# A change to a kernel

A Trainium2 kernel in Tile for eight cores. Each change is traced through the code before it is run; then its result is given, and at the end why.

## The inputs

From the reference program:

~~~python
kernel_name = 'mk_adaln_d1_jaxref_r8_82b141'
~~~

The reference program's inputs, by name, type and shape, before any split over the cores:

~~~text
L0_attn_hidden_states: bfloat16 [1, 1024, 512]
L0_attn_q_weight: bfloat16 [512, 512]
L0_attn_q_scale: bfloat16 [512]
L0_attn_k_weight: bfloat16 [128, 512]
L0_attn_k_scale: bfloat16 [128]
L0_attn_v_weight: bfloat16 [128, 512]
L0_attn_v_scale: bfloat16 [128]
L0_attn_o_weight: bfloat16 [512, 512]
L0_attn_o_scale: bfloat16 [512]
L0_ffn_gate_w: bfloat16 [16, 512]
L0_ffn_w_gate_up: bfloat16 [16, 256, 512]
L0_ffn_w_down: bfloat16 [16, 512, 128]
L0_ffn_shared_w_gate_up: bfloat16 [1024, 512]
L0_ffn_shared_w_down: bfloat16 [512, 512]
L0_c: bfloat16 [1, 512]
L0_wmod: bfloat16 [512, 3072]
~~~

## The kernel

This version passes the check below. Lines that stand in the diff are not repeated here, as marked.

~~~python
from concourse import mybir
import concourse.bass as bass
from concourse.masks import make_identity
CORES = ("core_a", "core_b", "hbm")
def input_shard_spec():
    return {
        "L0_attn_hidden_states": (None, CORES, None),
        "L0_attn_o_weight": (CORES, None),
        "L0_attn_o_scale": (CORES,),
        "L0_ffn_w_gate_up": (CORES, None, None),
# ... lines 11 to 16 stand in the diff
    bf, f32 = mybir.dt.bfloat16, mybir.dt.float32
    ACT = mybir.ActivationFunctionType
    ALU = mybir.AluOpType
    AX = mybir.AxisListType
    G8 = [list(range(8))]
    x_d = ins["L0_attn_hidden_states"]
    out_d = outs[0]
    V, S, P, T, D = nc.vector, nc.scalar, nc.gpsimd, nc.tensor, nc.sync
    from contextlib import ExitStack
    es = ExitStack()
    with es:
        pool = es.enter_context(tc.sbuf_pool(name="sb", bufs=1))
        ps = es.enter_context(tc.psum_pool(name="ps", bufs=1))
        def sb(name, shape, dt=bf, tag=None):
# ... lines 31 to 70 stand in the diff
        wdn = sb("wdn", [128, 8, 128])
# ... lines 72 to 382 stand in the diff
            T.matmul(lg[:], src[:, i % 4, :], gT[:, i % 4, :], start=(i == 0), stop=(i == 7))
        lgs = sb("lgs", [128, 16], f32)
        m8 = sb("m8", [128, 8], f32)
        V.tensor_copy(lgs[:], lg[:])
        V.max(m8[:], lgs[:])
        nm = sb("nm", [128, 1], f32)
        V.tensor_scalar(nm[:], m8[:, 0:1], -1.0, None, op0=ALU.mult)
        ex = sb("ex", [128, 16], f32)
        S.activation(ex[:], lgs[:], ACT.Exp, bias=nm[:])
        e8 = sb("e8", [128, 8], f32)
        V.max(e8[:], ex[:])
        den = sb("den", [128, 1], f32)
        V.tensor_tensor(den[:], e8[:, 0:1], e8[:, 1:2], op=ALU.add)
        V.reciprocal(den[:], den[:])
        rep = sb("rep", [128, 16], f32)
        V.memset(e8[:, 2:8], -2.0)
        V.match_replace(rep[:], e8[:], ex[:], -1.0)
        comb = sb("comb", [128, 16], f32)
        V.scalar_tensor_tensor(comb[:], rep[:], 0.0, ex[:], op0=ALU.max, op1=ALU.subtract)
        V.tensor_scalar(comb[:], comb[:], den[:], -1.0, op0=ALU.mult, op1=ALU.mult)
        cps = psum("misc", [16, 128], name="cps")
        T.transpose(cps[:], comb[:], idf[:])
        cTb = sb("cTb", [16, 128])
        V.tensor_copy(cTb[:], cps[:])
        f_ps = psum("pv", [128, 512], name="f_ps")
        nmm = 0
        for q in range(5):
            g_ps = psum("tA", [128, 4, 128], name="g_ps")
            u_ps = psum("tB", [128, 4, 128], name="u_ps")
            for k in range(4):
                for u, dst in ((0, g_ps), (1, u_ps)):
                    for c in range(4):
                        if q < 4:
                            e = 4 * q + k
                            o = ((e % 2) * 4 + c) * 256 + u * 128
                            w = p2all[:, e // 2, o:o + 128]
                        else:
                            o = 2048 + c * 128
                            w = p2all[:, u * 4 + k, o:o + 128]
                        T.matmul(dst[:, k, :], w, h2h[:, c, :], start=(c == 0), stop=(c == 3))
            tg = wk2.tile([128, 4, 128], f32, name="tg", bufs=2)
            w1 = wk2.tile([128, 4, 128], f32, name="w1", bufs=2)
            S.activation(tg[:], g_ps[:], ACT.Tanh, scale=0.5)
            V.scalar_tensor_tensor(w1[:], tg[:], 1.0, g_ps[:], op0=ALU.add, op1=ALU.mult)
            act = wk2.tile([128, 4, 128], bf, name="act")
            if q < 4:
                cb_ps = psum("sA", [128, 4, 128], name="cb_ps")
                for k in range(4):
                    T.matmul(cb_ps[:, k, :], sel[:, 4 * q + k, :], cTb[:], start=True, stop=True)
                V.tensor_tensor(w1[:], w1[:], u_ps[:], op=ALU.mult)
                V.tensor_tensor(act[:], w1[:], cb_ps[:], op=ALU.mult)
            else:
                V.scalar_tensor_tensor(act[:], w1[:], 0.5, u_ps[:], op0=ALU.mult, op1=ALU.mult)
            for k in range(4):
                if q < 4:
                    e = 4 * q + k
                    w = p3all[:, e // 2, (e % 2) * 512:(e % 2 + 1) * 512]
                else:
# ... lines 441 to 450 stand in the diff
~~~

## The check

Each version is built for the chip and then run in the instruction-level simulator with its race detector on. The run must end, and the outputs must be finite and agree with the reference within bounds. A version can fail by a data race, a semaphore race, a deadlock, NaN or inf, wrong values, a read of memory that it has not written, or a refusal by the build. The simulator fills memory that was never written with NaN and refuses most reads of bytes that still belong to an earlier tile. Tile gives a tile its slot at its first write; tiles of one tag take their slots in the order in which the code first writes them, while other ready work may be reordered; a deadlock over slots is found when the kernel is built.

## Change 1, to the kernel above

~~~diff
--- before.py
+++ after.py
@@ -11,6 +11,7 @@
         "L0_ffn_w_down": (CORES, None, None),
         "L0_ffn_shared_w_gate_up": (CORES, None),
         "L0_ffn_shared_w_down": (CORES, None),
+        "L0_wmod": (None, CORES),
     }
 def kernel(tc, ins, outs):
     nc = tc.nc
@@ -31,40 +32,216 @@
             return pool.tile(shape, dt, name=name, tag=tag or name)
         def psum(tag, shape, dt=f32, name=None):
             return ps.tile(shape, dt, name=name or ("ps_" + tag), tag=tag)
-        kall = sb("kall", [128, 8, 4, 128])
+        kall = [sb("kall%d" % i, [128, 8, 128]) for i in range(4)]
         vall = sb("vall", [128, 8, 8, 33])
-        modall = sb("modall", [128, 8, 5, 64], f32)
-        p1all = sb("p1all", [128, 8, 256])
+        modall = sb("modall", [128, 8, 3], f32)
+        p1all = sb("p1all", [128, 8, 384])
         p2all = sb("p2all", [128, 8, 2560])
         p3all = sb("p3all", [128, 8, 1280])
         oall = sb("oall", [128, 2, 8, 256])
         cc = es.enter_context(tc.collective(
-            replica_groups=G8, sems=8,
-            shared_outs=[kall[:], vall[:], modall[:], p1all[:], p2all[:], p3all[:], oall[:]]))
+            replica_groups=G8, sems=11,
+            shared_outs=[k_[:] for k_ in kall] + [vall[:], modall[:], p1all[:], p2all[:], p3all[:], oall[:]]))
+        nsend = [0]
+        def gather(dst, src, pat="R p f -> S p R f"):
+            i = nsend[0]
+            nsend[0] += 1
+            n = cc.remote_dma_broadcast_einops(dst, src, remote_sem=cc.sems[i], repeat=pat)
+            cc.wait_inc(cc.sems[i], n, acquire=[dst])
         es_early = ExitStack()
         early = es_early.enter_context(tc.sbuf_pool(name="early", bufs=1))
         def eb(name, shape, dt=bf):
             return early.tile(shape, dt, name=name)
+        ET = mybir.EngineType
+        es_m = ExitStack()
+        es_m.enter_context(tc.manual_schedule(engines={ET.PE, ET.Activation, ET.DVE, ET.Pool, ET.SP}))
         x = sb("x", [128, 512])
         wk = eb("wk", [128, 512])
         wv = eb("wv", [128, 512])
         wq = eb("wq", [128, 4, 512])
-        wm = eb("wm", [128, 4, 1024])
+        wm = eb("wm", [128, 4, 384])
         cT = eb("cT", [128, 4])
         qsc = eb("qsc", [128, 4])
         ksc = eb("ksc", [128, 1])
         vsc = eb("vsc", [128, 128])
-        wmod = ins["L0_wmod"]
         D.dma_start(out=x[:], in_=x_d[0])
-        S.dma_start(out=cT[:], in_=ins["L0_c"][0].rearrange("(p j) -> p j", j=4))
-        S.dma_start(out=wk[:], in_=ins["L0_attn_k_weight"][:, :])
-        wmv = wmod[:, :].rearrange("(p j) n -> p j n", j=4)
-        D.dma_start(out=wm[:], in_=wmv[:, :, 0:1024])
-        S.dma_start(out=ksc[:], in_=ins["L0_attn_k_scale"][:].unsqueeze(1))
+        D.dma_start(out=cT[:], in_=ins["L0_c"][0].rearrange("(p j) -> p j", j=4))
+        D.dma_start(out=wm[:], in_=ins["L0_wmod"][:, :].rearrange("(p j) n -> p j n", j=4))
+        D.dma_start(out=wk[:], in_=ins["L0_attn_k_weight"][:, :])
+        D.dma_start(out=ksc[:], in_=ins["L0_attn_k_scale"][:].unsqueeze(1))
+        wqv = ins["L0_attn_q_weight"][:, :].rearrange("(b p) h -> p b h", p=128)
+        D.dma_start(out=wq[:, 0], in_=wqv[:, 0])
+        D.dma_start(out=qsc[:], in_=ins["L0_attn_q_scale"][:].rearrange("(b p) -> p b", p=128))
         D.dma_start(out=wv[:], in_=ins["L0_attn_v_weight"][:, :])
-        S.dma_start(out=wq[:], in_=ins["L0_attn_q_weight"][:, :].rearrange("(b p) h -> p b h", p=128))
         D.dma_start(out=vsc[:], in_=ins["L0_attn_v_scale"][:].partition_broadcast(128))
-        S.dma_start(out=qsc[:], in_=ins["L0_attn_q_scale"][:].rearrange("(b p) -> p b", p=128))
+        D.dma_start(out=wq[:, 1:4], in_=wqv[:, 1:4])
+        idf = sb("idf", [128, 128], f32)
+        idb = sb("idb", [128, 128])
+        ones = sb("ones", [128, 128])
+        onesf = sb("onesf", [128, 128], f32)
+        nhalf = sb("nhalf", [128, 1], f32)
+        mone = sb("mone", [128, 2], f32)
+        zrow = sb("zrow", [128, 66])
+        sel = sb("sel", [16, 16, 128])
+        EKh = sb("EKh", [128, 4, 128])
+        EKl = sb("EKl", [128, 4, 128])
+        EQh = sb("EQh", [128, 4, 128])
+        EQl = sb("EQl", [128, 4, 128])
+        M = [sb("M%d" % i, [128, 128]) for i in range(4)]
+        vsrc = sb("vsrc", [128, 8, 33])
+        cT_dummy = sb("dummy", [128, 1], f32)
+        make_identity(nc, idf[:])
+        V.memset(nhalf[:], -0.5)
+        S.activation(cT_dummy[:], nhalf[:], ACT.Tanh)
+        V.memset(ones[:], 1.0)
+        V.memset(onesf[:], 1.0)
+        V.memset(mone[:], -1.0)
+        V.memset(zrow[:], 0.0)
+        for e in (EKh, EKl, EQh, EQl):
+            V.memset(e[:], 0.0)
+        for m_ in M:
+            V.memset(m_[:], 0.0)
+        V.memset(vsrc[:], 1.0)
+        V.tensor_copy(idb[:], idf[:])
+        idk = idb[:].rearrange("k (p g d) -> k p g d", p=4, g=2)
+        idq = idb[:].rearrange("k (g r d) -> k r g d", g=2, r=4)
+        def rows(e, o):
+            return e[:].rearrange("k p (g s) -> k p g s", g=2)[:, :, :, o:o + 16]
+        def ln_stats(src, name):
+            st = sb(name + "st", [128, 6], f32)
+            ag = sb(name + "ag", [128, 2], f32)
+            ve = sb(name + "ve", [128, 1], f32)
+            rs = sb(name + "rs", [128, 1], f32)
+            V.bn_stats(st[:], src)
+            V.bn_aggr(ag[:], st[:])
+            V.tensor_scalar(ve[:], ag[:, 1:2], 1e-5, None, op0=ALU.add)
+            P.tensor_tensor(rs[:], ve[:], nhalf[:], op=ALU.pow)
+            return ag, rs
+        ag1, rs1 = ln_stats(x[:], "ln1")
+        cf = eb("cf", [128, 4], f32)
+        th = eb("th", [128, 4], f32)
+        sc = eb("sc", [128, 4], f32)
+        sc2 = eb("sc2", [128, 4, 2])
+        S.activation(th[:], cT[:], ACT.Tanh, scale=0.5)
+        V.tensor_scalar(cf[:], cT[:], 0.5, None, op0=ALU.mult)
+        V.scalar_tensor_tensor(sc[:], th[:], 1.0, cf[:], op0=ALU.add, op1=ALU.mult)
+        V.tensor_copy(sc2[:, :, 0], sc[:])
+        V.tensor_tensor(sc2[:, :, 1], sc[:], sc2[:, :, 0], op=ALU.subtract)
+        mps = psum("misc", [128, 3, 2], name="mps")
+        for b in range(3):
+            for j in range(4):
+                T.matmul(mps[:, b, :], wm[:, j, b * 128:(b + 1) * 128], sc2[:, j, :], start=(j == 0), stop=(j == 3))
+        modo = sb("modo", [128, 3], f32)
+        n1 = sb("n1", [128, 512], f32, "lnn")
+        V.tensor_scalar(n1[:], x[:], ag1[:, 0:1], rs1[:], op0=ALU.subtract, op1=ALU.mult)
+        V.tensor_reduce(modo[:], mps[:], axis=AX.X, op=ALU.add)
+        gather(modall[:], modo[:])
+        modT = modall[:].rearrange("p r b -> p (r b)")
+        pk = psum("tA", [128, 4, 128], bf, name="pk")
+        for c in range(4):
+            T.transpose(pk[:, c, :], wk[:, c * 128:(c + 1) * 128], idb[:])
+        wkT = eb("wkT", [128, 4, 128])
+        S.activation(wkT[:], pk[:], ACT.Sign)
+        ssum = eb("ssum", [128, 5], f32)
+        ck = eb("ck", [128, 1], f32)
+        cq = eb("cq", [128, 4], f32)
+        V.tensor_reduce(ssum[:, 4:5], wk[:], axis=AX.X, op=ALU.add, apply_absolute_value=True)
+        V.tensor_scalar(ck[:], ssum[:, 4:5], 1.0 / 512, 1e-8, op0=ALU.mult, op1=ALU.max)
+        V.tensor_tensor(ck[:], ck[:], ksc[:], op=ALU.mult)
+        V.tensor_copy(rows(EKh, 0), idk)
+        V.tensor_copy(rows(EKh, 16), idk)
+        V.tensor_copy(rows(EKl, 32), idk)
+        kbias = sb("kbias", [128, 1], f32)
+        V.tensor_tensor(kbias[:], idf[:, 48:49], idf[:, 112:113], op=ALU.add)
+        def to_hT(n, name, scale, shift, tag):
+            pt = psum(tag, [128, 4, 128], f32, name=name + "pt")
+            h32 = sb(name + "h32", [128, 4, 128], f32, "h32")
+            hh = sb(name + "hh", [128, 4, 128])
+            hl = sb(name + "hl", [128, 4, 128])
+            for c in range(4):
+                T.transpose(pt[:, c, :], n[:, c * 128:(c + 1) * 128], idf[:])
+            for c in range(4):
+                S.activation(h32[:, c, :], pt[:, c, :], ACT.Identity, bias=shift[c], scale=scale[c])
+                V.tensor_scalar(hh[:, c, :], pt[:, c, :], scale[c], shift[c], op0=ALU.mult, op1=ALU.add)
+            for c in range(4):
+                P.tensor_tensor(hl[:, c, :], h32[:, c, :], hh[:, c, :], op=ALU.subtract)
+            return hh, hl
+        ca1 = sb("ca1", [128, 4], f32)
+        V.tensor_scalar(ca1[:], modT[:, 4:8], 1.0, None, op0=ALU.add)
+        hh, hl = to_hT(n1, "h1", [ca1[:, c:c + 1] for c in range(4)], [modT[:, c:c + 1] for c in range(4)], "pv")
+        def proj(dst, lhs, rhs):
+            for i in range(8):
+                T.matmul(dst, lhs(i), rhs(i), start=(i == 0), stop=(i == 7))
+        def hsrc(i):
+            return (hh, hl)[i // 4][:, i % 4, :]
+        kps = psum("sA", [128, 128], name="kps")
+        proj(kps[:], lambda i: wkT[:, i % 4, :], hsrc)
+        k32 = eb("k32", [128, 128], f32)
+        khi = eb("khi", [128, 128])
+        klo = eb("klo", [128, 128])
+        S.activation(k32[:], kps[:], ACT.Identity, scale=ck[:])
+        V.tensor_scalar(khi[:], kps[:], ck[:], None, op0=ALU.mult)
+        V.tensor_tensor(klo[:], k32[:], khi[:], op=ALU.subtract)
+        ksrc = sb("ksrc", [128, 4, 128])
+        kse = psum("sB", [128, 4, 128], name="kse")
+        for p_ in range(4):
+            T.matmul(kse[:, p_, :], EKh[:, p_, :], khi[:], start=True, stop=False)
+            T.matmul(kse[:, p_, :], EKl[:, p_, :], klo[:], start=False, stop=True)
+        S.activation(ksrc[:, 0], kse[:, 0], ACT.Identity, bias=kbias[:])
+        gather(kall[0][:], ksrc[:, 0])
+        S.activation(ksrc[:, 1:4], kse[:, 1:4], ACT.Identity, bias=kbias[:])
+        for p_ in range(1, 4):
+            gather(kall[p_][:], ksrc[:, p_])
+        wqT = eb("wqT", [128, 4, 4, 128])
+        q32 = eb("q32", [128, 4, 128], f32)
+        qhi = sb("qhi", [128, 4, 128])
+        qlo = sb("qlo", [128, 4, 128])
+        qsel = sb("qsel", [128, 4, 4, 128])
+        V.tensor_copy(rows(EQh, 0), idq)
+        V.tensor_copy(rows(EQh, 32), idq)
+        V.tensor_copy(rows(EQl, 16), idq)
+        def q_block(b):
+            V.tensor_reduce(ssum[:, b:b + 1], wq[:, b], axis=AX.X, op=ALU.add, apply_absolute_value=True)
+            V.tensor_scalar(cq[:, b:b + 1], ssum[:, b:b + 1], 1.0 / 512, 1e-8, op0=ALU.mult, op1=ALU.max)
+            V.scalar_tensor_tensor(cq[:, b:b + 1], cq[:, b:b + 1], 0.25, qsc[:, b:b + 1], op0=ALU.mult, op1=ALU.mult)
+            pq = psum("tB" if b % 2 == 0 else "tA", [128, 4, 128], bf, name="pq%d" % b)
+            for c in range(4):
+                T.transpose(pq[:, c, :], wq[:, b, c * 128:(c + 1) * 128], idb[:])
+            S.activation(wqT[:, b], pq[:], ACT.Sign)
+            qps = psum("misc", [128, 128], name="qps%d" % b)
+            proj(qps[:], lambda i: wqT[:, b, i % 4, :], hsrc)
+            S.activation(q32[:, b], qps[:], ACT.Identity, scale=cq[:, b:b + 1])
+            V.tensor_scalar(qhi[:, b], qps[:], cq[:, b:b + 1], None, op0=ALU.mult)
+            V.tensor_tensor(qlo[:, b], q32[:, b], qhi[:, b], op=ALU.subtract)
+            qse = psum("pv", [128, 4, 128], name="qse%d" % b)
+            for r in range(4):
+                T.matmul(qse[:, r, :], EQh[:, r, :], qhi[:, b], start=True, stop=False)
+                T.matmul(qse[:, r, :], EQl[:, r, :], qlo[:, b], start=False, stop=True)
+            S.copy(qsel[:, b], qse[:])
+        q_block(0)
+        pvv = psum("tA", [128, 4, 128], bf, name="pvv")
+        for c in range(4):
+            T.transpose(pvv[:, c, :], wv[:, c * 128:(c + 1) * 128], idb[:])
+        wvT = eb("wvT", [128, 4, 128])
+        wvA = eb("wvA", [128, 4, 128])
+        S.activation(wvT[:], pvv[:], ACT.Sign)
+        S.activation(wvA[:], pvv[:], ACT.Abs)
+        sv = psum("misc", [128, 128], name="sv")
+        for c in range(4):
+            T.matmul(sv[:], ones[:], wvA[:, c, :], start=(c == 0), stop=(c == 3))
+        cv = eb("cv", [128, 128], f32)
+        V.tensor_scalar(cv[:], sv[:], 1.0 / 512, 1e-8, op0=ALU.mult, op1=ALU.max)
+        V.tensor_tensor(cv[:], cv[:], vsc[:], op=ALU.mult)
+        vps = psum("sA", [128, 128], name="vps")
+        proj(vps[:], hsrc, lambda i: wvT[:, i % 4, :])
+        v32 = eb("v32", [128, 128], f32)
+        V.tensor_tensor(v32[:], vps[:], cv[:], op=ALU.mult)
+        v3 = v32[:].rearrange("p (g d) -> p g d", d=16)
+        V.tensor_copy(vsrc[:, :, 0:16], v3)
+        vlast = V.tensor_tensor(vsrc[:, :, 16:32], v3, vsrc[:, :, 0:16], op=ALU.subtract)
+        gather(vall[:].rearrange("p r a b -> p r (a b)"), vsrc[:].rearrange("p a b -> p (a b)"))
+        for b in range(1, 4):
+            q_block(b)
         wo = sb("wo", [64, 512])
         osc = sb("osc", [128, 64])
         wgu = sb("wgu", [128, 4, 512])
@@ -72,311 +249,194 @@
         sgu = sb("sgu", [128, 512])
         sdn = sb("sdn", [64, 512])
         gw = sb("gw", [16, 512])
-        wm2 = sb("wm2", [128, 4, 4, 64])
-        pid = D.partition_id()
-        D.dma_start(out=wo[:], in_=ins["L0_attn_o_weight"][:, :])
+        first = D.dma_start(out=wo[:], in_=ins["L0_attn_o_weight"][:, :])
+        tc.add_manual_dep(first.ins, vlast.ins.name, mybir.DependencyInfo(mybir.DependencyClass.Sync, mybir.DependencyReason.DATA), reason="late loads behind the V send")
         D.dma_start(out=osc[:], in_=ins["L0_attn_o_scale"][:].partition_broadcast(128))
-        for i, kind in enumerate((2, 3, 4, 5)):
-            D.dma_start(out=wm2[:, :, i, :], in_=wmv[:, :, bass.ds(pid * 64 + kind * 512, 64)])
         D.dma_start(out=wgu[:], in_=ins["L0_ffn_w_gate_up"][:, :, :].rearrange("e (b p) h -> p (e b) h", p=128))
+        D.dma_start(out=sgu[:], in_=ins["L0_ffn_shared_w_gate_up"][:, :])
         D.dma_start(out=wdn[:], in_=ins["L0_ffn_w_down"][:, :, :].rearrange("e (b p) i -> p (e b) i", p=128))
-        D.dma_start(out=sgu[:], in_=ins["L0_ffn_shared_w_gate_up"][:, :])
         D.dma_start(out=sdn[:], in_=ins["L0_ffn_shared_w_down"][:, :])
         D.dma_start(out=gw[:], in_=ins["L0_ffn_gate_w"][:, :])
-        idf = sb("idf", [128, 128], f32)
-        idb = sb("idb", [128, 128])
-        ones = sb("ones", [128, 128])
-        nhalf = sb("nhalf", [128, 1], f32)
-        mone = sb("mone", [128, 2], f32)
-        zrow = sb("zrow", [128, 66])
-        make_identity(nc, idf[:])
-        P.tensor_copy(idb[:], idf[:])
-        V.memset(ones[:], 1.0)
-        V.memset(nhalf[:], -0.5)
-        V.memset(mone[:], -1.0)
-        V.memset(zrow[:], 0.0)
-        EKh = sb("EKh", [128, 4, 128])
-        EKl = sb("EKl", [128, 4, 128])
-        EQh = sb("EQh", [128, 4, 128])
-        EQl = sb("EQl", [128, 4, 128])
-        for e in (EKh, EKl, EQh, EQl):
-            P.memset(e[:], 0.0)
-        idk = idb[:].rearrange("k (p g d) -> k p g d", p=4, g=2)
-        idq = idb[:].rearrange("k (g r d) -> k r g d", g=2, r=4)
-        def rows(e, o):
-            return e[:].rearrange("k p (g s) -> k p g s", g=2)[:, :, :, o:o + 16]
-        for p_ in range(1):
-            P.tensor_copy(rows(EKh, 0), idk)
-            P.tensor_copy(rows(EKh, 16), idk)
-            P.tensor_copy(rows(EKl, 32), idk)
-            P.tensor_copy(rows(EQh, 0), idq)
-            P.tensor_copy(rows(EQh, 32), idq)
-            P.tensor_copy(rows(EQl, 16), idq)
-        kbias = sb("kbias", [128, 1], f32)
-        P.tensor_tensor(kbias[:], idf[:, 48:49], idf[:, 112:113], op=ALU.add)
-        M = [sb("M%d" % i, [128, 128]) for i in range(4)]
-        for m_ in M:
-            P.memset(m_[:], 0.0)
-        sel = sb("sel", [16, 16, 128])
-        P.tensor_scalar(sel[:], idf[0:16, 0:16].unsqueeze(2).broadcast_to([16, 16, 128]), 0.5, None, op0=ALU.mult)
-        cf = eb("cf", [128, 4], f32)
-        th = eb("th", [128, 4], f32)
-        sc = eb("sc", [128, 4], f32)
-        sc2 = sb("sc2", [128, 4, 2])
-        S.activation(th[:], cT[:], ACT.Tanh, scale=0.5)
-        V.tensor_scalar(cf[:], cT[:], 0.5, None, op0=ALU.mult)
-        V.scalar_tensor_tensor(sc[:], th[:], 1.0, cf[:], op0=ALU.add, op1=ALU.mult)
-        V.tensor_copy(sc2[:, :, 0], sc[:])
-        V.tensor_tensor(sc2[:, :, 1], sc[:], sc2[:, :, 0], op=ALU.subtract)
-        mps = psum("misc", [128, 8, 2])
-        for b in range(8):
-            for j in range(4):
-                T.matmul(mps[:, b, :], wm[:, j, b * 128:(b + 1) * 128], sc2[:, j, :], start=(j == 0), stop=(j == 3))
-        modT = sb("modT", [128, 8], f32)
-        V.tensor_reduce(modT[:], mps[:], axis=AX.X, op=ALU.add)
-        ca1 = sb("ca1", [128, 4], f32)
-        V.tensor_scalar(ca1[:], modT[:, 4:8], 1.0, None, op0=ALU.add)
-        def layernorm(src, name):
-            st = sb(name + "st", [128, 6], f32)
-            ag = sb(name + "ag", [128, 2], f32)
-            ve = sb(name + "ve", [128, 1], f32)
-            rs = sb(name + "rs", [128, 1], f32)
-            nb = sb(name + "nb", [128, 1], f32)
-            n = sb(name + "n", [128, 512], f32, "lnn")
-            V.bn_stats(st[:], src)
-            V.bn_aggr(ag[:], st[:])
-            V.tensor_scalar(ve[:], ag[:, 1:2], 1e-5, None, op0=ALU.add)
-            P.tensor_tensor(rs[:], ve[:], nhalf[:], op=ALU.pow)
-            V.scalar_tensor_tensor(nb[:], ag[:, 0:1], -1.0, rs[:], op0=ALU.mult, op1=ALU.mult)
-            S.activation(n[:], src, ACT.Identity, bias=nb[:], scale=rs[:])
-            return n
-        def to_hT(n, name, scale, shift, tag):
-            pt = psum(tag, [128, 4, 128], f32, name=name + "pt")
-            h32 = sb(name + "h32", [128, 4, 128], f32, "h32")
-            hh = sb(name + "hh", [128, 4, 128])
-            hl = sb(name + "hl", [128, 4, 128])
-            for c in range(4):
-                T.transpose(pt[:, c, :], n[:, c * 128:(c + 1) * 128], idf[:])
-            for c in range(4):
-                S.activation(h32[:, c, :], pt[:, c, :], ACT.Identity, bias=shift[c], scale=scale[c])
-                V.tensor_scalar(hh[:, c, :], pt[:, c, :], scale[c], shift[c], op0=ALU.mult, op1=ALU.add)
-            V.tensor_tensor(hl[:], h32[:], hh[:], op=ALU.subtract)
-            return hh, hl
-        n1 = layernorm(x[:], "ln1")
-        ssum = eb("ssum", [128, 5], f32)
-        ck = eb("ck", [128, 1], f32)
-        cq = eb("cq", [128, 4], f32)
-        V.tensor_reduce(ssum[:, 4:5], wk[:], axis=AX.X, op=ALU.add, apply_absolute_value=True)
-        V.tensor_scalar(ck[:], ssum[:, 4:5], 1.0 / 512, 1e-8, op0=ALU.mult, op1=ALU.max)
-        V.tensor_tensor(ck[:], ck[:], ksc[:], op=ALU.mult)
-        wkT = eb("wkT", [128, 4, 128])
-        wvT = eb("wvT", [128, 4, 128])
-        wvA = eb("wvA", [128, 4, 128])
-        wqT = eb("wqT", [128, 4, 4, 128])
-        pk = psum("tA", [128, 4, 128], bf, name="pk")
-        for c in range(4):
-            T.transpose(pk[:, c, :], wk[:, c * 128:(c + 1) * 128], idb[:])
-        S.activation(wkT[:], pk[:], ACT.Sign)
-        hh, hl = to_hT(n1, "h1", [ca1[:, c:c + 1] for c in range(4)], [modT[:, c:c + 1] for c in range(4)], "pv")
-        pvv = psum("tB", [128, 4, 128], bf, name="pvv")
-        for c in range(4):
-            T.transpose(pvv[:, c, :], wv[:, c * 128:(c + 1) * 128], idb[:])
-        S.activation(wvT[:], pvv[:], ACT.Sign)
-        S.activation(wvA[:], pvv[:], ACT.Abs)
-        kps = psum("sA", [128, 128], name="kps")
-        for i in range(8):
-            src = (hh, hl)[i // 4]
-            T.matmul(kps[:], wkT[:, i % 4, :], src[:, i % 4, :], start=(i == 0), stop=(i == 7))
-        k32 = eb("k32", [128, 128], f32)
-        khi = eb("khi", [128, 128])
-        klo = eb("klo", [128, 128])
-        S.activation(k32[:], kps[:], ACT.Identity, scale=ck[:])
-        V.tensor_scalar(khi[:], kps[:], ck[:], None, op0=ALU.mult)
-        V.tensor_tensor(klo[:], k32[:], khi[:], op=ALU.subtract)
-        kse = psum("sB", [128, 4, 128], name="kse")
-        for p_ in range(4):
-            T.matmul(kse[:, p_, :], EKh[:, p_, :], khi[:], start=True, stop=False)
-            T.matmul(kse[:, p_, :], EKl[:, p_, :], klo[:], start=False, stop=True)
-        ksrc = sb("ksrc", [128, 4, 128])
-        S.activation(ksrc[:], kse[:], ACT.Identity, bias=kbias[:])
-        def gather(i, dst, src, pat="R p f -> S p R f"):
-            n = cc.remote_dma_broadcast_einops(dst, src, remote_sem=cc.sems[i], repeat=pat)
-            cc.wait_inc(cc.sems[i], n, acquire=[dst])
-        gather(0, kall[:].rearrange("p r a b -> p r (a b)"), ksrc[:].rearrange("p a b -> p (a b)"))
-        sv = psum("misc", [128, 128], name="sv")
-        for c in range(4):
-            T.matmul(sv[:], ones[:], wvA[:, c, :], start=(c == 0), stop=(c == 3))
-        cv = eb("cv", [128, 128], f32)
-        V.tensor_scalar(cv[:], sv[:], 1.0 / 512, 1e-8, op0=ALU.mult, op1=ALU.max)
-        V.tensor_tensor(cv[:], cv[:], vsc[:], op=ALU.mult)
-        vps = psum("sA", [128, 128], name="vps")
-        for i in range(8):
-            src = (hh, hl)[i // 4]
-            T.matmul(vps[:], src[:, i % 4, :], wvT[:, i % 4, :], start=(i == 0), stop=(i == 7))
-        v32 = eb("v32", [128, 128], f32)
-        vsrc = sb("vsrc", [128, 8, 33])
-        P.memset(vsrc[:], 1.0)
-        V.tensor_tensor(v32[:], vps[:], cv[:], op=ALU.mult)
-        v3 = v32[:].rearrange("p (g d) -> p g d", d=16)
-        V.tensor_copy(vsrc[:, :, 0:16], v3)
-        V.tensor_tensor(vsrc[:, :, 16:32], v3, vsrc[:, :, 0:16], op=ALU.subtract)
-        gather(1, vall[:].rearrange("p r a b -> p r (a b)"), vsrc[:].rearrange("p a b -> p (a b)"))
-        V.tensor_reduce(ssum[:, 0:4], wq[:], axis=AX.X, op=ALU.add, apply_absolute_value=True)
-        V.tensor_scalar(cq[:], ssum[:, 0:4], 1.0 / 512, 1e-8, op0=ALU.mult, op1=ALU.max)
-        V.scalar_tensor_tensor(cq[:], cq[:], 0.25, qsc[:], op0=ALU.mult, op1=ALU.mult)
-        q32 = eb("q32", [128, 4, 128], f32)
-        qhi = sb("qhi", [128, 4, 128])
-        qlo = sb("qlo", [128, 4, 128])
-        qsel = sb("qsel", [128, 4, 4, 128])
-        for b in range(4):
-            pq = psum("tA" if b % 2 == 0 else "tB", [128, 4, 128], bf, name="pq%d" % b)
-            for c in range(4):
-                T.transpose(pq[:, c, :], wq[:, b, c * 128:(c + 1) * 128], idb[:])
-            S.activation(wqT[:, b], pq[:], ACT.Sign)
-            qps = psum("pv", [128, 128], name="qps%d" % b)
-            for i in range(8):
-                src = (hh, hl)[i // 4]
-                T.matmul(qps[:], wqT[:, b, i % 4, :], src[:, i % 4, :], start=(i == 0), stop=(i == 7))
-            S.activation(q32[:, b], qps[:], ACT.Identity, scale=cq[:, b:b + 1])
-            V.tensor_scalar(qhi[:, b], qps[:], cq[:, b:b + 1], None, op0=ALU.mult)
-            P.tensor_tensor(qlo[:, b], q32[:, b], qhi[:, b], op=ALU.subtract)
-            qse = psum("misc", [128, 4, 128], name="qse%d" % b)
-            for r in range(4):
-                T.matmul(qse[:, r, :], EQh[:, r, :], qhi[:, b], start=True, stop=False)
-                T.matmul(qse[:, r, :], EQl[:, r, :], qlo[:, b], start=False, stop=True)
-            S.copy(qsel[:, b], qse[:])
-        pay1 = sb("pay1", [128, 256])
+        pay1 = sb("pay1", [128, 384])
         pay2 = sb("pay2", [128, 2560])
         pay3 = sb("pay3", [128, 1280])
-        modp = sb("modp", [128, 5, 64], f32)
         woA = sb("woA", [128, 4, 64])
-        pw = psum("tA", [128, 4, 64], bf, name="pw")
-        for c in range(4):
-            T.transpose(pw[:, c, :], wo[:, c * 128:(c + 1) * 128], idb[0:64, 0:64])
-        S.activation(pay1[:].rearrange("p (c o) -> p c o", c=4), pw[:], ACT.Sign)
-        S.activation(woA[:], pw[:], ACT.Abs)
-        so = psum("misc", [128, 64], name="so")
-        for c in range(4):
-            T.matmul(so[:], ones[:], woA[:, c, :], start=(c == 0), stop=(c == 3))
-        V.tensor_scalar(modp[:, 0, :], so[:], 1.0 / 512, 1e-8, op0=ALU.mult, op1=ALU.max)
-        P.tensor_tensor(modp[:, 0, :], modp[:, 0, :], osc[:], op=ALU.mult)
-        screp = sb("screp", [128, 2, 4, 128])
-        P.tensor_copy(screp[:], sc2[:].rearrange("p j t -> p t j").unsqueeze(3).broadcast_to([128, 2, 4, 128]))
-        mp2 = psum("pv", [128, 4, 64], name="mp2")
-        for i in range(8):
-            T.matmul(mp2[:], screp[:, i // 4, i % 4, :], wm2[:, i % 4, :, :], start=(i == 0), stop=(i == 7))
-        mraw = sb("mraw", [128, 4, 64], f32)
-        S.copy(mraw[:], mp2[:])
-        mg = mraw[:, 0:4:3, :]
-        mabs = sb("mabs", [128, 2, 64], f32)
-        msgn = sb("msgn", [128, 2, 64], f32)
-        S.activation(mabs[:], mg, ACT.Abs)
-        P.tensor_scalar(mabs[:], mabs[:], 0.25, None, op0=ALU.max)
-        P.tensor_scalar(msgn[:], mg, 0.0, None, op0=ALU.is_ge)
-        P.tensor_scalar(msgn[:], msgn[:], 2.0, -1.0, op0=ALU.mult, op1=ALU.add)
-        P.tensor_tensor(modp[:, 1:5:3, :], msgn[:], mabs[:], op=ALU.mult)
-        P.tensor_copy(modp[:, 2, :], mraw[:, 1, :])
-        P.tensor_scalar(modp[:, 3, :], mraw[:, 2, :], 1.0, None, op0=ALU.add)
-        gather(2, modall[:].rearrange("p r a b -> p r (a b)"), modp[:].rearrange("p a b -> p (a b)"))
-        gather(3, p1all[:], pay1[:])
-        for e in range(2):
-            for c in range(4):
-                pg = psum(("tA", "tB")[c % 2], [128, 2, 128], bf, name="pg")
-                for u in range(2):
-                    T.transpose(pg[:, u, :], wgu[:, e * 2 + u, c * 128:(c + 1) * 128], idb[:])
-                S.copy(pay2[:, (e * 4 + c) * 256:(e * 4 + c + 1) * 256], pg[:].rearrange("p a b -> p (a b)"))
-        pg = psum("tA", [128, 4, 128], bf, name="pgs")
-        for c in range(4):
-            T.transpose(pg[:, c, :], sgu[:, c * 128:(c + 1) * 128], idb[:])
-        S.copy(pay2[:, 2048:2560], pg[:].rearrange("p a b -> p (a b)"))
-        gather(4, p2all[:], pay2[:])
-        for e in range(2):
-            pg = psum("tB", [128, 4, 128], bf, name="pgd")
+        gT = sb("gT", [128, 4, 16])
+        es_early.close()
+        wk2 = es.enter_context(tc.sbuf_pool(name="work", bufs=3))
+        def pay_wo():
+            pw = psum("pv", [128, 4, 64], bf, name="pw")
+            for c in range(4):
+                T.transpose(pw[:, c, :], wo[:, c * 128:(c + 1) * 128], idb[0:64, 0:64])
+            S.activation(pay1[:, 0:256].rearrange("p (c o) -> p c o", c=4), pw[:], ACT.Sign)
+            S.activation(woA[:], pw[:], ACT.Abs)
+            so = psum("misc", [128, 64], name="so")
+            for c in range(4):
+                T.matmul(so[:], ones[:], woA[:, c, :], start=(c == 0), stop=(c == 3))
+            co = pay1[:, 256:384].bitcast(f32)
+            cow = sb("cow", [128, 64], f32)
+            S.activation(cow[:], so[:], ACT.Copy, scale=1.0 / 512)
+            P.tensor_scalar(cow[:], cow[:], 1e-8, None, op0=ALU.max)
+            P.tensor_tensor(co, cow[:], osc[:], op=ALU.mult)
+            gather(p1all[:], pay1[:])
+        def pay_gu(e, c):
+            pg = psum(("misc", "pv")[c % 2], [128, 2, 128], bf, name="pg")
+            for u in range(2):
+                T.transpose(pg[:, u, :], wgu[:, e * 2 + u, c * 128:(c + 1) * 128], idb[:])
+            S.copy(pay2[:, (e * 4 + c) * 256:(e * 4 + c + 1) * 256], pg[:].rearrange("p a b -> p (a b)"))
+        def pay_sgu():
+            pg = psum("misc", [128, 4, 128], bf, name="pgs")
+            for c in range(4):
+                T.transpose(pg[:, c, :], sgu[:, c * 128:(c + 1) * 128], idb[:])
+            S.copy(pay2[:, 2048:2560], pg[:].rearrange("p a b -> p (a b)"))
+            gather(p2all[:], pay2[:])
+        def pay_dn(e):
+            pg = psum(("pv", "misc")[e], [128, 4, 128], bf, name="pgd")
             for b in range(4):
                 T.transpose(pg[:, b, :], wdn[:, e * 4 + b, :], idb[:])
             S.copy(pay3[:, e * 512:(e + 1) * 512], pg[:].rearrange("p a b -> p (a b)"))
-        pg = psum("tA", [128, 4, 64], bf, name="pgsd")
-        for c in range(4):
-            T.transpose(pg[:, c, :], sdn[:, c * 128:(c + 1) * 128], idb[0:64, 0:64])
-        S.copy(pay3[:, 1024:1280], pg[:].rearrange("p a b -> p (a b)"))
-        gather(5, p3all[:], pay3[:])
-        gT = sb("gT", [128, 4, 16])
-        pgt = psum("misc", [128, 4, 16], bf, name="pgt")
-        for c in range(4):
-            T.transpose(pgt[:, c, :], gw[:, c * 128:(c + 1) * 128], idb[0:16, 0:16])
-        S.copy(gT[:], pgt[:])
+        def pay_sdn():
+            pg = psum("pv", [128, 4, 64], bf, name="pgsd")
+            for c in range(4):
+                T.transpose(pg[:, c, :], sdn[:, c * 128:(c + 1) * 128], idb[0:64, 0:64])
+            S.copy(pay3[:, 1024:1280], pg[:].rearrange("p a b -> p (a b)"))
+            gather(p3all[:], pay3[:])
+            pgt = psum("misc", [128, 4, 16], bf, name="pgt")
+            for c in range(4):
+                T.transpose(pgt[:, c, :], gw[:, c * 128:(c + 1) * 128], idb[0:16, 0:16])
+            S.copy(gT[:], pgt[:])
         ofull = sb("ofull", [128, 512], f32)
         oT = sb("oT", [128, 4, 2, 128])
-        es_early.close()
-        wk2 = es.enter_context(tc.sbuf_pool(name="work", bufs=3))
         STG = ("sA", "sB")
         TTG = ("tA", "tB")
-        for p_ in range(4):
-            for r in range(4):
-                m_ = M[(p_ * 4 + r) % 4]
-                for g in range(2):
-                    b0 = 64 * g
-                    s_ps = psum(STG[g], [128, 1024], name="s_ps%d" % g)
-                    for hf in range(2):
-                        T.matmul(s_ps[:, hf * 512:(hf + 1) * 512], qsel[b0:b0 + 48, p_, r, :],
-                                 kall[b0:b0 + 48, hf * 4:hf * 4 + 4, p_, :], start=True, stop=True)
-                    V.tensor_reduce(m_[:, b0 + 48:b0 + 49], s_ps[:], axis=AX.X, op=ALU.max, negate=True)
-                qa = psum("misc", [128, 128], name="qa")
-                T.matmul(qa[:], EQh[:, r, :], qhi[:, p_], start=True, stop=False)
-                T.matmul(qa[:], EQl[:, r, :], qlo[:, p_], start=False, stop=False)
-                T.matmul(qa[:], m_[:], idb[:], start=False, stop=True)
-                qs = wk2.tile([128, 128], bf, name="qs")
-                S.copy(qs[:], qa[:])
-                pr = wk2.tile([128, 2, 8, 128], bf, name="pr")
-                for hf in range(2):
-                    for g in range(2):
-                        b0 = 64 * g
-                        st = psum(TTG[g], [128, 4, 128], name="st%d" % g)
-                        for c in range(4):
-                            T.matmul(st[:, c, :], kall[b0:b0 + 49, hf * 4 + c, p_, :], qs[b0:b0 + 49, :], start=True, stop=True)
-                        S.activation(pr[:, g, hf * 4:hf * 4 + 4, :], st[:], ACT.Exp)
-                o_ps = psum("pv", [128, 2, 33], name="o_ps")
-                T.matmul(o_ps[:].rearrange("p a b -> p (a b)"), idb[:], zrow[:], start=True, stop=False, skip_group_check=True)
+        prs, qss = {}, {}
+        def sm_tile(g):
+            return psum(STG[g], [128, 2, 512], name="s_ps%d" % g)
+        def sm_mm(i, g, t, hf):
+            p_, r = divmod(i, 4)
+            b0 = 64 * g
+            T.matmul(t[:, hf, :], qsel[b0:b0 + 64, p_, r, :],
+                     kall[p_][b0:b0 + 64, hf * 4:hf * 4 + 4, :], start=True, stop=True)
+        def sm_max(i, g, t):
+            V.tensor_reduce(M[i % 4][:, 64 * g + 48:64 * g + 49], t[:], axis=AX.XY, op=ALU.max, negate=True)
+        def qa_(i):
+            p_, r = divmod(i, 4)
+            qa = psum("misc", [128, 128], name="qa")
+            T.matmul(qa[:], EQh[:, r, :], qhi[:, p_], start=True, stop=False)
+            T.matmul(qa[:], EQl[:, r, :], qlo[:, p_], start=False, stop=False)
+            T.matmul(qa[:], M[i % 4][:], idb[:], start=False, stop=True)
+            qss[i] = wk2.tile([128, 128], bf, name="qs")
+            S.copy(qss[i][:], qa[:])
+            prs[i] = wk2.tile([128, 2, 8, 128], bf, name="pr")
+        def st_mm(i, g, hf, t, cs):
+            p_, r = divmod(i, 4)
+            b0 = 64 * g
+            for c in cs:
+                T.matmul(t[:, c, :], kall[p_][b0:b0 + 64, hf * 4 + c, :], qss[i][b0:b0 + 64, :], start=True, stop=True)
+        def st_half(i, g, hf):
+            t = psum(TTG[hf], [128, 4, 128], name="st%d" % hf)
+            st_mm(i, g, hf, t, range(4))
+            S.activation(prs[i][:, g, hf * 4:hf * 4 + 4, :], t[:], ACT.Exp)
+        def pv_(i):
+            p_, r = divmod(i, 4)
+            pr = prs[i]
+            o_ps = psum("pv", [128, 2, 33], name="o_ps")
+            T.matmul(o_ps[:].rearrange("p a b -> p (a b)"), idb[:], zrow[:], start=True, stop=False, skip_group_check=True)
+            for g in range(2):
                 for c in range(8):
-                    for g in range(2):
-                        T.matmul(o_ps[:, g, :], pr[:, g, c, :], vall[:, c, 2 * p_ + g, :], start=False, stop=(c == 7), skip_group_check=True)
-                o_sb = wk2.tile([128, 2, 33], f32, name="o_sb")
-                S.copy(o_sb[:], o_ps[:])
-                rec = wk2.tile([128, 2, 1], f32, name="rec")
-                osum = wk2.tile([128, 2, 16], f32, name="osum")
-                P.tensor_tensor(rec[:, :, 0], o_sb[:, :, 32], mone[:], op=ALU.pow)
-                P.tensor_tensor(osum[:], o_sb[:, :, 0:16], o_sb[:, :, 16:32], op=ALU.add)
-                ov = ofull[:, p_ * 128:(p_ + 1) * 128].rearrange("q (g r d) -> q g r d", g=2, r=4)[:, :, r, :]
-                P.tensor_tensor(ov, osum[:], rec[:].broadcast_to([128, 2, 16]), op=ALU.mult)
-            ohi = wk2.tile([128, 128], bf, name="ohi")
-            olo = wk2.tile([128, 128], bf, name="olo")
-            ovp = ofull[:, p_ * 128:(p_ + 1) * 128]
-            P.tensor_copy(ohi[:], ovp)
-            P.tensor_tensor(olo[:], ovp, ohi[:], op=ALU.subtract)
+                    T.matmul(o_ps[:, g, :], pr[:, g, c, :], vall[:, c, 2 * p_ + g, :], start=False, stop=(c == 7), skip_group_check=True)
+            o_sb = wk2.tile([128, 2, 33], f32, name="o_sb")
+            S.copy(o_sb[:], o_ps[:])
+            rec = wk2.tile([128, 2, 1], f32, name="rec")
+            osum = wk2.tile([128, 2, 16], f32, name="osum")
+            P.tensor_tensor(rec[:, :, 0], o_sb[:, :, 32], mone[:], op=ALU.pow)
+            P.tensor_tensor(osum[:], o_sb[:, :, 0:16], o_sb[:, :, 16:32], op=ALU.add)
+            ov = ofull[:, p_ * 128:(p_ + 1) * 128].rearrange("q (g r d) -> q g r d", g=2, r=4)[:, :, r, :]
+            P.tensor_tensor(ov, osum[:], rec[:].broadcast_to([128, 2, 16]), op=ALU.mult)
+            if r == 3:
+                ohi = wk2.tile([128, 128], bf, name="ohi")
+                olo = wk2.tile([128, 128], bf, name="olo")
+                ovp = ofull[:, p_ * 128:(p_ + 1) * 128]
+                P.tensor_copy(ohi[:], ovp)
+                P.tensor_tensor(olo[:], ovp, ohi[:], op=ALU.subtract)
+                ohl[p_] = (ohi, olo)
+        ohl = {}
+        def ot_(p_):
+            ohi, olo = ohl[p_]
             pot = psum("misc", [128, 2, 128], bf, name="pot")
             T.transpose(pot[:, 0, :], ohi[:], idb[:])
             T.transpose(pot[:, 1, :], olo[:], idb[:])
             S.copy(oT[:, p_], pot[:])
+        tA = sm_tile(0)
+        sm_mm(0, 0, tA, 0)
+        sm_mm(0, 0, tA, 1)
+        sm_max(0, 0, tA)
+        extra = {0: [pay_wo], 1: [lambda e=e, c=c: pay_gu(e, c) for e in range(2) for c in range(4)] + [pay_sgu],
+                 2: [lambda: pay_dn(0), lambda: pay_dn(1), pay_sdn]}
+        NI = 16
+        for i in range(NI + 3):
+            if i < NI:
+                tB = sm_tile(1)
+                sm_mm(i, 1, tB, 0)
+                sm_mm(i, 1, tB, 1)
+                sm_max(i, 1, tB)
+            if 0 <= i - 2 < NI:
+                st_half(i - 2, 0, 0)
+                st_half(i - 2, 0, 1)
+            if 0 <= i - 1 < NI:
+                qa_(i - 1)
+            if 0 <= i - 3 < NI:
+                pv_(i - 3)
+            if i >= 7 and (i - 7) % 4 == 0:
+                ot_((i - 7) // 4)
+            for f in extra.get(i, ()):
+                f()
+            if i + 1 < NI:
+                tA = sm_tile(0)
+                sm_mm(i + 1, 0, tA, 0)
+                sm_mm(i + 1, 0, tA, 1)
+                sm_max(i + 1, 0, tA)
+            if 0 <= i - 2 < NI:
+                st_half(i - 2, 1, 0)
+                st_half(i - 2, 1, 1)
+        ot_(3)
+        es_m.close()
+        gab = sb("gab", [128, 2, 4], f32)
+        gsg = sb("gsg", [128, 2, 4], f32)
+        gsel = modT.rearrange("p (k b) -> p k b", k=6)[:, 2:6:3, :]
+        S.activation(gab[:], gsel, ACT.Abs)
+        P.tensor_scalar(gab[:], gab[:], 0.25, None, op0=ALU.max)
+        P.tensor_scalar(gsg[:], gsel, 0.0, None, op0=ALU.is_ge)
+        P.tensor_scalar(gsg[:], gsg[:], 2.0, -1.0, op0=ALU.mult, op1=ALU.add)
+        P.tensor_tensor(gab[:], gab[:], gsg[:], op=ALU.mult)
+        grow = []
+        for k_ in range(2):
+            dg = sb("dg%d" % k_, [128, 4, 128], f32, ("wgu", "dg1")[k_])
+            for c in range(4):
+                P.tensor_scalar(dg[:, c, :], idf[:], gab[:, k_, c:c + 1], None, op0=ALU.mult)
+            gp = psum("misc", [128, 4, 128], name="gp%d" % k_)
+            for c in range(4):
+                T.matmul(gp[:, c, :], onesf[:], dg[:, c, :], start=True, stop=True)
+            gr = sb("grow%d" % k_, [128, 512], f32)
+            S.copy(gr[:], gp[:].rearrange("p a b -> p (a b)"))
+            grow.append(gr)
+        cb1 = sb("cb1", [128, 4], f32)
+        P.tensor_scalar(cb1[:], modT[:, 16:20], 1.0, None, op0=ALU.add)
+        P.memset(sel[:], 0.5)
+        P.tensor_tensor(sel[:], sel[:], idb[0:16, 0:16].unsqueeze(2).broadcast_to([16, 16, 128]), op=ALU.mult)
+        cg = sb("cg", [128, 512], f32)
+        r8 = "p (r f) -> p r f"
+        P.tensor_tensor(cg[:].rearrange(r8, r=8), p1all[:, :, 256:384].bitcast(f32), grow[0][:].rearrange(r8, r=8), op=ALU.mult)
         y_ps = psum("sA", [128, 512], name="y_ps")
         for i in range(8):
             T.matmul(y_ps[:], oT[:, i // 2, i % 2, :], p1all[:, :, (i // 2) * 64:(i // 2 + 1) * 64], start=(i == 0), stop=(i == 7))
-        r8 = "p (r f) -> p r f"
-        cg = sb("cg", [128, 512], f32, "mabsx")
-        P.tensor_tensor(cg[:].rearrange(r8, r=8), modall[:, :, 0, :], modall[:, :, 1, :], op=ALU.mult)
         x1 = sb("x1", [128, 512], f32)
         V.tensor_tensor(x1[:], y_ps[:], cg[:], op=ALU.mult)
         V.tensor_tensor(x1[:], x1[:], x[:], op=ALU.add)
-        n2 = layernorm(x1[:], "ln2")
-        mrow = sb("mrow", [128, 2, 512], f32, "wgu")
-        for k_ in range(2):
-            P.tensor_copy(mrow[:, k_].rearrange(r8, r=8), modall[:, :, 2 + k_, :])
-        mtp = psum("misc", [128, 8], name="mtp")
-        for i in range(8):
-            k_, c = i // 4, i % 4
-            T.matmul(mtp[:, i:i + 1], mrow[:, k_, c * 128:(c + 1) * 128], idf[:, 0:1], start=True, stop=True)
-        mT2 = sb("mT2", [128, 8], f32)
-        S.copy(mT2[:], mtp[:])
-        h2h, h2l = to_hT(n2, "h2", [mT2[:, 4 + c:5 + c] for c in range(4)], [mT2[:, c:c + 1] for c in range(4)], "pv")
+        ag2, rs2 = ln_stats(x1[:], "ln2")
+        n2 = sb("n2", [128, 512], f32, "lnn")
+        V.tensor_scalar(n2[:], x1[:], ag2[:, 0:1], rs2[:], op0=ALU.subtract, op1=ALU.mult)
+        h2h, h2l = to_hT(n2, "h2", [cb1[:, c:c + 1] for c in range(4)], [modT[:, 12 + c:13 + c] for c in range(4)], "pv")
         lg = psum("misc", [128, 16], name="lg")
         for i in range(8):
             src = (h2h, h2l)[i // 4]
@@ -441,10 +501,10 @@
                     w = p3all[:, :, 1024 + k * 64:1024 + (k + 1) * 64]
                 T.matmul(f_ps[:], act[:, k, :], w, start=(nmm == 0), stop=(nmm == 19))
                 nmm += 1
-        fo = sb("fo", [128, 512], f32, "screp")
+        fo = sb("fo", [128, 512], f32, "dg1")
         ob = sb("ob", [128, 512])
-        V.tensor_tensor(fo[:].rearrange(r8, r=8), f_ps[:].rearrange(r8, r=8), modall[:, :, 4, :], op=ALU.mult)
+        V.tensor_tensor(fo[:].rearrange(r8, r=8), f_ps[:].rearrange(r8, r=8), grow[1][:].rearrange(r8, r=8), op=ALU.mult)
         V.tensor_tensor(ob[:], fo[:], x1[:], op=ALU.add)
         for hf in range(2):
-            gather(6 + hf, oall[:, hf], ob[:, hf * 256:(hf + 1) * 256])
+            gather(oall[:, hf], ob[:, hf * 256:(hf + 1) * 256])
             D.dma_start(out=out_d[0].rearrange("(r p) f -> p r f", p=128)[:, :, hf * 256:(hf + 1) * 256], in_=oall[:, hf])
~~~

### Trace

1. Hunks in order.
 - Spec: `"L0_wmod": (None, CORES)`.
 - Setup: `kall` becomes four tiles [128,8,128]; `modall` [128,8,3] f32; `p1all` 384 wide; `sems=11`; `gather` numbers its own semaphores; `manual_schedule` over five engines.
 - Loads: all on `D`; `wm` [128,4,384]; `wq` in two pieces.
 - Constants and masks move to the front, mostly to `V`.
 - Modulation is computed as three column blocks and gathered; K is sent in four sends; Q goes block by block.
 - Late loads sit behind `vlast`; `es_early.close()` moves up.
 - Attention becomes a software pipeline over `i` with payload work inside; PSUM tags sA, sB, tA, tB, pv, misc.
 - After `es_m.close()`: gates, `grow`, `sel`, `cg`, `ln2`, and the end with tag "dg1".

2. Modulation indices. The table held 6 kinds of 512, as the old `pid * 64 + kind * 512` shows, so 3072 columns; one core gets 384, which fits `wm`. Block b of rank r covers columns 384r+128b, so `"p r b -> p (r b)"` gives block 3r+b, and kind = block // 4. `modT[:, 0:4]` is shift and `4:8` scale, as before. Old kinds 2, 3, 4, 5 were gate, shift, scale, gate; the new reads are `[:, 2:6:3, :]` (kinds 2 and 5), `12 + c` (kind 3) and `16:20` (kind 4). All agree. Shard order against rank is the same relation that `L0_attn_o_weight` and `p1all` rely on.

3. Semaphores. Sends: modall 1, kall 4, vall 1, p1, p2, p3 3, oall 2; the sum is 11 and `sems=11`. Each index is used once, so no other send can fill a wait. Could the waits lock the cores against each other under a fixed order? Every core traces the same order, and each `wait_inc` stands after its own send. A wait on any queue therefore needs only sends that peers reach without passing that wait. No cycle.

4. Sources of sends. `ksrc[:, 0]` is written before the first send; `ksrc[:, 1:4]` is a disjoint range. `vsrc` column 32 keeps the early `V.memset(vsrc[:], 1.0)`. `modo` is fully written by the reduce of [128,3,2] over X. `pay1[:, 0:256]` is written by Sign and `256:384` by `P.tensor_tensor(co, ...)` through the f32 bitcast: 64 f32 are 256 bytes, 128 bf16, starting at byte 512, aligned. Could the halves of an f32 look like bf16 NaN in transit? The DMA copies bytes, with no cast; the reader bitcasts back to f32 in `cg`. Whether a finiteness test would look at raw payload halves is not shown by any line; it stays a small residual risk.

5. PSUM size. sA and sB [128,2,512] f32 are 4 KiB, two banks each; tA, tB, pv and misc one each: 4+4 = 8 banks. Every other tile of these tags is at most 2 KiB (`gp`, `qse` and `st` exactly 2 KiB). Each score matmul writes 512 f32, one bank.

6. Widened contraction, 48/49 rows to 64. What lies in rows 49..63? `ksrc` row 48 of each half gets 1 from `kbias`; rows 49..63 come from zero columns of EKh/EKl, so 0. `qsel` rows 48..63 are from zero EQ columns, so 0, and row 48 adds 0·1 to the scores. `qs` row 48 holds -max from `M`, times 1. All M and E tiles are memset on `V` before their copies and maxima. Everything is written, and values equal the old ones.

7. Row tiles. The Trainium skill says two TensorE writes from different row tiles must not meet in one bank. For g=0 and g=1 scores go to sA and sB. `st_half` now chooses `TTG[hf]`, so tA serves both g. Each `t` is a separate tile, though: the g=1 first write needs the slot, released only after the Exp that read the g=0 matmuls. That read orders the two; closed.

8. Pipeline by hand. Before the loop: sA scores for 0.
 - i=0: sB scores for 0, `pay_wo`, sA scores for 1. M[0] then has both columns.
 - i=1: `qa_(0)` reads M[0] and writes qss[0].
 - i=2: `st_half(0,0,*)`, `qa_(1)`, then `st_half(0,1,*)`.
 - i=3: `pv_(0)` after all of prs[0] is written; meanwhile prs[1] is being filled.
 - i=7: `ot_(0)`; ohl[0] was set by `pv_(3)` at i=6.
 - i=15: last sB scores, no `i + 1` scores, `ot_(2)`, whose ohl[2] came from `pv_(11)` at i=14.
 - i=17: `st_half(15,...)`; i=18: `pv_(15)`; then `ot_(3)`.
 M[i % 4] is rewritten for i+4 long after `qa_(i)`.

9. Slots. At i the live `pr` tiles are i-2 and i-3, and `qs` i-1 and i-2, against 3 buffers. Does any first write wait for a reader placed later in a fixed queue? sA and sB are read by `sm_max` right after their matmuls; tA/tB by Exp; pv by `S.copy`, in `pay_wo` by `S.activation`; misc by `S.copy` in `qa_`, `pot`, and the payloads, `so` by `S.activation`. Every old tile's reader precedes the next tile's first write in trace order, so fixed queues have no backward edge. Early phase: misc runs mps, qps0, sv, qps1..3; pv runs h1pt, qse0..3; tA runs pk, pvv, pq1, pq3; all read before the next use. The work pool can reuse early space, whose accessors all precede `es_early.close()`.

10. The added edge names `first.ins` and `vlast.ins.name`. If `first` waits on `vlast`, the wait is for earlier work, since all that `vlast` needs is traced before it: loads, compute and the `modall` gather. If read the other way, `vlast` would wait for a load that needs nothing from `V`. Neither makes a cycle through the printed lines.

11. Accumulation. `kse` groups start and stop one after another, so `start=True` clearing the bank's bits hurts no open group. `o_ps` opens both halves with the zero matmul, then adds with `start=False`; swapping the g and c loops leaves each sum intact. `mps` groups are sequential.

12. Gates and tail. `dg` is idf times `gab[:, k_, c]`, a diagonal; `onesf` transposed times it gives gab[n,c] on every row, so `grow[:, c*128+n]` is the gate row, both operands f32. The clamp chain is the old one, sign by is_ge times max(|g|, 0.25). `sel` is 0.5 times identity, as before, and its first use is `cb_ps`. "wgu" is reused by `dg0` after `pay_gu`; `fo` reuses "dg1" after its matmul. Pool operands (`cow`, `osc`, `modT`, `p1all`, `grow`) are all SBUF; `so` is taken out of PSUM by `S.activation` first. `V.tensor_tensor` on `f_ps` has one PSUM input. `cg` is [128,8,64] in both factors and equals old scale times gate.

13. Late data. `x` stays resident; `idb` in `pay_*` was written early; `gT` is written at i=2 and read in the router. `q_block(b)` reads `wq[:, b]`, covered by the loads of block 0 and blocks 1:4. `cT_dummy` has no reader and needs none.

14. Weighing. The riskiest new access is tA/tB serving both row halves under a fixed order; the Exp read between tiles closes it. The semaphore count is exact, the `modT` indices match, and the 64-row contraction reads only written zeros. What remains is the behaviour of `manual_schedule` with collectives and the packed f32 payload, neither contradicted by a line. The forecast is that the version passes.

Verdict before the run: it passes the check (chance of passing: 72 in 100).

### Result

The version produced NaN or inf.

~~~text
concourse.bass_interp.WorkerFailure: Worker process crashed during simulation: 2 (exit code 1), 3 (exit code 1), 8 (exit code 1)
Worker 2 raised bass_rust.NonfiniteError: pay1_464 has 128 nan elements, 0.26041666666666663%
(The other workers' errors are in this exception's `raised`, and on stderr.)
~~~

## Trying a fix

Step 4 found it. `pay1` holds 128 × 384 = 49152 bf16 elements; 128 NaNs are 0.2604%. `ones` makes `co` equal on every partition, so one f32 half with a NaN pattern spoils one column. Finite bf16 high and low parts are needed.

~~~diff
--- before.py
+++ after.py
@@ -274,9 +274,10 @@
             for c in range(4):
                 T.matmul(so[:], ones[:], woA[:, c, :], start=(c == 0), stop=(c == 3))
-            co = pay1[:, 256:384].bitcast(f32)
             cow = sb("cow", [128, 64], f32)
             S.activation(cow[:], so[:], ACT.Copy, scale=1.0 / 512)
             P.tensor_scalar(cow[:], cow[:], 1e-8, None, op0=ALU.max)
-            P.tensor_tensor(co, cow[:], osc[:], op=ALU.mult)
+            P.tensor_tensor(cow[:], cow[:], osc[:], op=ALU.mult)
+            P.tensor_copy(pay1[:, 256:320], cow[:])
+            P.tensor_tensor(pay1[:, 320:384], cow[:], pay1[:, 256:320], op=ALU.subtract)
             gather(p1all[:], pay1[:])
         def pay_gu(e, c):
@@ -427,5 +428,6 @@
         cg = sb("cg", [128, 512], f32)
         r8 = "p (r f) -> p r f"
-        P.tensor_tensor(cg[:].rearrange(r8, r=8), p1all[:, :, 256:384].bitcast(f32), grow[0][:].rearrange(r8, r=8), op=ALU.mult)
+        P.tensor_tensor(cg[:].rearrange(r8, r=8), p1all[:, :, 256:320], p1all[:, :, 320:384], op=ALU.add)
+        P.tensor_tensor(cg[:], cg[:], grow[0][:], op=ALU.mult)
         y_ps = psum("sA", [128, 512], name="y_ps")
         for i in range(8):
~~~

Every column of `pay1` is now a real finite bf16 number, and 64 + 64 columns keep the width, the send and `sems=11`. No new tile is needed. The sum of both parts carries about 16 significant bits, as the `ohi`/`olo` pair does, so a changed expert choice is unlikely. The main risk is a later fault in the rebuilt attention pipeline or tail that this error hid. Chance of passing: 83 in 100.

The patched version passed the check.

The pass confirms that no tested access of `pay1` met NaN or inf, and that the two-part scale stays within the bounds; nothing ran on a chip. The patch only quiets the check, since the original bytes were right. It gives up the exact f32 scale for about 16 significant bits. "Finite bf16 high and low parts are needed" is too strong: a separate f32 send, as `modo` to `modall`, should also do, with a twelfth semaphore.

## Why change 1 failed

The rule is a finiteness test on operands as they are read, though not on every kind of read, in the dtype of the view they are read through; here that is bf16, as in the message, whose percentage counts bf16 elements. The tested access is likely `gather(p1all[:], pay1[:])`. Before the change the scales travelled in `modp` and `modall`, both f32.

On a chip only the checker objects: source and destination are both bf16, and the Trainium skill's DMA page ties a cast to differing dtypes, so bytes would be copied and bitcast back.

The trace in hindsight. Step 4 reached the place and asked "Could the halves of an f32 look like bf16 NaN in transit?" Its answer, "The DMA copies bytes, with no cast", concerns the chip. The check lists NaN or inf as a failure apart from wrong values, and the message shows that the simulator tests `pay1` itself, not only the outputs.

The size of the risk was assumed, not counted. The shapes give 64 low halves per core over eight cores, 512 chances; if the low bits are spread evenly, about one in 256 is a NaN pattern. About two expected hits make failure more likely than not under such a test. Step 14 still listed the packed payload as something no line contradicts. In the patched version each of those columns is a rounded bf16 number, so the count no longer applies.

Step 3 also reasoned about a `wait_inc` that a queue must pass. By default it only announces a count and holds no engine; the later accesses of the acquired buffer wait. Its count of 11 sends and its conclusion stand.

To carry over. When a change packs f32 values into a bf16 tile through a bitcast and sends the tile under its bf16 type, count the low halves over all cores and expect a finiteness test in the dtype of the view that the send reads to meet a NaN pattern, even though the bytes survive the copy.
